# A change to a kernel

A Trainium2 kernel in raw Bass. Each change is traced through the code before it is run; then its result is given, and at the end why.

## The inputs

From the reference program:

~~~python
kernel_name = 'mk_prb_d2_jaxref_r4_de5c35'
~~~

The reference program's inputs, by name, type and shape:

~~~text
L0_attn_x: float32 [8, 512, 256]
L0_attn_Wq: float32 [256, 1024]
L0_attn_Wk: float32 [256, 1024]
L0_attn_Wv: float32 [256, 1024]
L0_attn_Wproj: float32 [1024, 256]
L0_attn_q_rms_w: float32 [64]
L0_attn_k_rms_w: float32 [64]
L0_attn_omega: float32 [16]
L0_attn_u: float32 [16, 64]
L0_ffn_gate_w: float32 [32, 256]
L0_ffn_gate_b: float32 [32]
L0_ffn_w1: float32 [32, 257, 1024]
L0_ffn_w2: float32 [32, 1025, 256]
L1_attn_W_K: float32 [256, 256]
L1_attn_W_V: float32 [256, 256]
L1_attn_W1: float32 [64, 256]
L1_attn_W2: float32 [256, 64]
L1_attn_m1: float32 [64, 256]
L1_attn_m2: float32 [256, 64]
L1_ffn_router_w: float32 [16, 256]
L1_ffn_router_b: float32 [16]
L1_ffn_w1: float32 [1024, 256]
L1_ffn_b1: float32 [1024]
L1_ffn_w2: float32 [256, 1024]
L1_ffn_b2: float32 [256]
~~~

## The kernel

This version passes the check below. Parts that the changes do not touch are left out, as marked.

~~~python
import math
from collections import namedtuple
from contextlib import ExitStack
import concourse.bass as bass
import concourse.mybir as mybir
F32 = mybir.dt.float32
F32R = mybir.dt.float32r
U32 = mybir.dt.uint32
ALU = mybir.AluOpType
ACT = mybir.ActivationFunctionType
AX = mybir.AxisListType
P = 128
# ... lines 13 to 15 left out
class Signal:
    def __init__(self, ctx, nc, name, per, unit=1):
        self.per, self.unit = per, unit
        self.sem = ctx.enter_context(nc.semaphore(name))
    def at(self, turn, n=None):
        n = self.per if n is None else n
        return max(turn * (self.per * self.unit) + n * self.unit, 0)
# ... lines 23 to 25 left out
        self.sem = ctx.enter_context(nc.semaphore(name))
# ... lines 27 to 30 left out
def share(nc, ctx, name, *sets):
    out, most = [], 0
    for tiles in sets:
# ... lines 34 to 36 left out
    ctx.enter_context(nc.sbuf_tensor(name, [P, most], F32))
# ... lines 38 to 41 left out
def build(nc, t, out):
    x_in = t["L0_attn_x"]
    B, T, C = x_in.shape
    NT = T // P
# ... lines 46 to 49 left out
    F = t["L0_ffn_w1"].shape[2]
# ... lines 51 to 55 left out
    GRP = P // E
# ... lines 57 to 63 left out
    with ExitStack() as whole:
        def sb_in(ctx):
            return lambda name, shape, dt=F32: ctx.enter_context(nc.sbuf_tensor(name, shape, dt))
        def banks(ctx, n, name):
            return [ctx.enter_context(nc.psum_tensor(f"{name}{i}", [P, 512], F32)) for i in range(n)]
        sb = sb_in(whole)
        ident = sb("ident", [P, P])
        merged = sb("merged", [P, KC, E, B])
        half = sb("half", [P, 16])
        carrier = whole.enter_context(nc.semaphore("carrier"))
        with ExitStack() as ctx, nc.Block() as block:
            s_zero = ctx.enter_context(nc.semaphore("s_zero"))
            @block.gpsimd
            def _(eng):
                eng.memset(ident[:, :], 0.0).then_inc(s_zero, 1)
                eng.memset(half[:, :], -0.5)
                eng.wait_ge(s_zero, 1)
                eng.affine_select(out=ident[:, :], in_=ident[:, :], compare_op=ALU.not_equal, fill=1.0,
                                  base=0, pattern=[[-1, P]], channel_multiplier=1)
        g = dict(nc=nc, B=B, T=T, C=C, NT=NT, KC=KC, H=H, D=D, HP=HP, E=E, F=F, NB=NB, HC=HC, M1=M1, TOPK=TOPK, GRP=GRP,
                 sb_in=sb_in, banks=banks, ident=ident, merged=merged, half=half, carrier=carrier,
# ... lines 85 to 91 left out
    KC, HP, NT, T, C, H, D = (g[k] for k in ("KC", "HP", "NT", "T", "C", "H", "D"))
# ... lines 93 to 133 left out
def route_tokens(nc, t, g):
    B, T, C, NT, KC, E, H, D = (g[k] for k in ("B", "T", "C", "NT", "KC", "E", "H", "D"))
    ident, merged, half = g["ident"], g["merged"], g["half"]
# ... lines 137 to 142 left out
    with ExitStack() as ctx:
# ... lines 144 to 200 left out
        with nc.Block() as block:
            @block.sync
            def _(eng):
                def get(b):
                    eng.dma_start(x[b % SLOTS][:, :, :], t["L0_attn_x"][b].rearrange("(n p) c -> p n c", p=P)).then_inc(load[b % SLOTS].sem, 16)
                get(0)
                eng.dma_start(gate_in[:, :], t["L0_ffn_gate_w"]).then_inc(gate_load.sem, 16)
                eng.dma_start(gate_b[:, :], t["L0_ffn_gate_b"].unsqueeze(1)).then_inc(gate_load.sem, 16)
                get(1)
                get(2)
# ... lines 211 to 218 left out
                for b in range(B):
                    put(b)
                    if b + 3 < B:
                        eng.wait_ge(xn_done.sem, xn_done.at(b))
                        get(b + 3)
# ... lines 224 to 230 left out
            def _(eng):
                eng.wait_ge(gate_load.sem, gate_load.at(0))
                for k in range(KC):
                    m = eng.transpose(bP[:, k * E:(k + 1) * E], gate_in[:, k * P:(k + 1) * P], ident[0:E, 0:E])
                m.then_inc(gate_t.sem, 1)
                def turn_x(b):
                    eng.wait_ge(lo_done.sem, lo_done.at(b - 2))
                    eng.wait_ge(xn_done.sem, xn_done.at(b))
                    for k in range(KC):
                        for n in range(NT):
                            m = eng.transpose(bT[b % 2][k][:, n * P:(n + 1) * P], xn[b % SLOTS][:, n, k * P:(k + 1) * P], ident[:, :])
                        m.then_inc(pe_xT.sem, 1)
                def gate(b):
# ... lines 244 to 247 left out
                    for k in range(KC):
                        eng.wait_ge(lo_done.sem, lo_done.at(b, k + 1))
                        for w, a in ((gT_hi, x_lo), (gT_lo, x_hi), (gT_hi, x_hi)):
                            m = eng.matmul(bL[0:E, :], w[:, k, :], a[:, k, :], start=start,
                                           stop=(k == KC - 1 and w is gT_hi and a is x_hi))
                            start = False
                    m.then_inc(pe_gate.sem, 1)
                def turn_pick(b):
                    eng.wait_ge(pick_done.sem, pick_done.at(b))
                    eng.wait_ge(pickT_done.sem, pickT_done.at(b - 1))
                    for n in range(NT):
                        m = eng.transpose(bP[:, n * E:(n + 1) * E], pick[:, b % 2, n * P:(n + 1) * P], ident[0:E, 0:E])
# ... lines 260 to 353 left out
            def _(eng):
                def power(b):
# ... lines 356 to 358 left out
                    eng.tensor_tensor(rstd[:, u, :], var[:, u, :], half[:, 0:NT], ALU.pow).then_inc(rstd_done.sem, 1)
# ... lines 360 to 390 left out
                for b in range(B):
# ... lines 392 to 395 left out
                    if b == 2:
                        eng.wait_ge(u_max.sem, u_max.at(0))
                        eng.tensor_tensor(ss[:, :], ss[:, :], half[:, 0:H], ALU.pow).then_inc(u_rs.sem, 1)
# ... lines 399 to 500 left out
def attend(nc, t, out, g):
    B, T, C, NT, KC, H, D, HP, E, F, GRP = (g[k] for k in (
        "B", "T", "C", "NT", "KC", "H", "D", "HP", "E", "F", "GRP"))
    merged, eo_d = g["merged"], g["eo_d"]
    FW = F // GRP
    NF = FW // P
    NTURN = B * HP
# ... lines 508 to 510 left out
    ident = g["ident"]
# ... lines 512 to 519 left out
    with ExitStack() as ctx:
# ... lines 521 to 532 left out
        shift32 = sb("shift32", [P, NT, 2])
        qT = sb("qT", [P, T])
        kT = sb("kT", [P, T])
        scores, hidden = share(
            nc, ctx, "area_p",
            tuple((f"prob{u}{h}", [P, off[NT]], F32) for u in range(2) for h in range(2)) + (
                ("probT0", [P, off[NT]], F32), ("probT1", [P, off[NT]], F32), ("v", [P, 3, NT, P], F32)),
            (("hT_hi", [P, HC, T], F32R), ("hT_lo", [P, HC, T], F32R), ("mem", [M1 + 1, T], F32)))
        prob = [[scores[f"prob{u}{h}"] for h in range(2)] for u in range(2)]
        probT = [scores[f"probT{h}"] for h in range(2)]
        v = scores["v"]
        low = sb("low", [P, 2 * NT])
        den = sb("dens", [P, 2 * NT])
        rec = sb("rec", [P, 2 * NT])
        area_y = sb("area_y", [P, HP * T])
        yT = area_y[:, :].rearrange("p (h n) -> p h n", h=HP)
        xr = sb("xr", [P, NT, C])
        lnv = sb("lnv", [P, NT * 4])
        r0 = sb("r0", [P, NT * 4])
        nw = sb("nw", [P, NT * 4])
        area_w1 = sb("area_w1", [P, KC * F])
        w1 = area_w1[:, :].rearrange("p (k f) -> p k f", k=KC)
        bias1 = sb("bias1", [P, FW])
        area_w2 = sb("area_w2", [P, GRP * NF * C])
        w2 = area_w2[:, :].rearrange("p (j c) -> p j c", j=GRP * NF)
        hid = sb("hid", [P, 2, FW])
        hidT = sb("hidT", [P, NF, P])
        eo = sb("eo", [P, C])
# ... lines 561 to 570 stand in the diff
        w1_load, w2_load, eo_store = ev("w1_load", 1, 16), ev("w2_load", 1, 16), ev("eo_store", 1, 16)
        bias1_load, bias2_load, biased = ev("bias1_load", GRP, 16), ev("bias2_load", 1, 16), ev("biased", 1)
        pe_q, pe_t, pe_s, pe_y, pe_o = ev("pe_q", NT), ev("pe_t", 3), ev("pe_s", 8), ev("pe_y", 1), ev("pe_o", 4)
        pe_p0, pe_p1 = ev("pe_p0", 3), ev("pe_p1", 3)
        pe_h, pe_hT, pe_eo = ev("pe_h", 1), ev("pe_hT", 1), ev("pe_eo", 1)
        raw_A, squared, r0_done, gate_exp = ev("raw_A", NT - 1), ev("squared", 1), ev("r0_done", 2), ev("gate_exp", 2)
        kT_done, kaug_done, exp_done = ev("kT_done", 1), ev("kaug_done", 1), ev("p_exp", 8)
        pt0_A, pt1_A, y_done, hid_done = ev("pt0_A", 2), ev("pt1_A", 2), ev("y_done", 1), ev("hid_done", 1)
        raw_D, ssd, newton, norm_done = ev("raw_D", 1), ev("ssd", 2), ev("newton", 3), ev("norm_done", 1)
        gate_in, gate_g, qT_done, maxed = ev("gate_in", 2), ev("gate_g", 1), ev("qT_done", 1), ev("maxed", 8)
        rec_done, p_done, pt0_D, pt1_D = ev("rec_done", 2), ev("p_done", 2), ev("pt0_D", 1), ev("pt1_D", 1)
        o_done, hidT_done, eo_done = ev("o_done", 4), ev("hidT_done", 1), ev("eo_done", 1)
        aug_done, v_done = ev("aug_done", 6), ev("v_done", 1)
        tok_done = ev("tok_done", 1)
        pe_prep = ev("pe_prep", 1)
        prep_hi, prep_done, spread_set, prepared = ev("prep_hi", 1), ev("prep_done", 1), ev("spread_set", 4), ev("prepared", 1)
        def begins_in(s):
            return 2 * (s // 4) + s % 4 if s < NTURN and s % 4 < 2 else None
        def ends_in(s):
            return 2 * (s // 4) + s % 4 - 2 if s < NTURN and s % 4 >= 2 else None
        l2 = g["l2_weights"]
        up_hi, up_lo, downT_hi, downT_lo = (l2[k] for k in ("up_hi", "up_lo", "downT_hi", "downT_lo"))
        readT_hi, readT_lo, spread, shutT = (l2[k] for k in ("readT_hi", "readT_lo", "spread", "shutT"))
        sp, m1T, rT, number = (l2[k] for k in ("sp", "m1T", "rT", "number"))
        jobs = [((m1T[:, :, :],), M1, [m1n[:, k * P:(k + 1) * P] for k in range(KC)]),
                ((rT[:, :, :],), NB, [rn[:, k * P:(k + 1) * P] for k in range(KC)]),
                ((backT[0:M1, :],), P, [m2n[:, k, :] for k in range(KC)])]
        for k in range(KC):
# ... lines 599 to 606 left out
        def filled(n):
            dst, width, srcs = jobs[n]
            rows, cols = dst[0].shape[0], width * len(srcs or (0,) * KC)
            view = bQ[n % 2][0:rows, 0:cols]
            return view.rearrange("p (a b) -> p a b", b=dst[0].shape[2]) if len(dst[0].shape) == 3 else view
        jobs_at = {(NTURN - 2, 0): (0, 1), (NTURN - 2, 1): (2, 3), (NTURN - 2, 2): (4,), (NTURN - 2, 3): (5,),
                   (NTURN - 1, 0): (6,), (NTURN - 1, 1): (7,), (NTURN - 1, 2): (8,), (NTURN - 1, 3): (9,),
                   (NTURN, 0): (10,), (NTURN, 1): (11,)}
        second = second_layer(nc, t, out, dict(
            g, ctx=ctx, up_hi=up_hi, up_lo=up_lo, downT_hi=downT_hi, downT_lo=downT_lo, readT_hi=readT_hi, readT_lo=readT_lo,
            spread=spread, shutT=shutT, rT=rT, number=number, area_raw=area_raw, area_sq=area_sq, hidden=hidden,
            area_y=area_y, area_w1=area_w1, area_w2=area_w2, bF=bS[0:2], bR=bS[2], bU=bQ, bD=bR[0:2], bMem=bR[2],
            x1_stored=xr_store, prepared=prepared))
        with nc.Block() as block:
            @block.sync
            def _(eng):
# ... lines 623 to 626 left out
                def load_w1(m):
# ... lines 628 to 630 left out
                    for j in range(GRP):
                        eng.dma_start(bias1[j * E:(j + 1) * E, :], t["L0_ffn_w1"][m, C, j * FW:(j + 1) * FW].partition_broadcast(E)).then_inc(
                            bias1_load.sem, 16)
                def load_w2(m):
                    eng.wait_ge(pe_eo.sem, pe_eo.at(m - 1))
# ... lines 636 to 656 left out
                for s in range(NTURN + 1):
                    b = s // HP
                    if begins_in(s) is not None and begins_in(s) + 1 < E:
# ... lines 660 to 671 left out
                    if ends_in(s) is not None:
                        store_eo(ends_in(s))
                        if ends_in(s) + 1 < E:
                            load_w2(ends_in(s) + 1)
# ... lines 676 to 687 left out
            def _(eng):
                def project(j, n):
                    if n == 0:
                        eng.wait_ge(xT_load[(j // HP) % 2].sem, xT_load[(j // HP) % 2].at(j // HP // 2 - 1))
                        eng.wait_ge(raw_A.sem, raw_A.at(j - 1, 2))
                    elif n == 1:
                        eng.wait_ge(raw_A.sem, raw_A.at(j - 1, 3))
                    elif n == 2:
                        eng.wait_ge(raw_D.sem, raw_D.at(j))
                    else:
                        eng.wait_ge(raw_A.sem, raw_A.at(j, 1))
                    start = True
                    for k in range(KC):
                        for a, w in ((xT_lo, w_hi), (xT_hi, w_lo), (xT_hi, w_hi)):
                            m = eng.matmul(bQ[n % 2][:, 0:W], a[:, (j // HP) % 2, k, n * P:(n + 1) * P], w[:, k, j % HP, :],
                                           start=start, stop=(k == KC - 1 and a is xT_hi and w is w_hi))
                            start = False
                    m.then_inc(pe_q.sem, 1)
                def scores(c):
                    for h in range(2):
                        i, at = place[c, h]
                        rows = slice(h * D, (h + 1) * D)
                        eng.matmul(bS[i][:, at:at + (c + 1) * P], qT[rows, c * P:(c + 1) * P], kT[rows, 0:(c + 1) * P],
                                   start=True, stop=False)
                    for h in range(2):
                        i, at = place[c, h]
                        rows = slice(h * D, (h + 1) * D)
                        m = eng.matmul(bS[i][:, at:at + (c + 1) * P], qaug[rows, c * P:(c + 1) * P],
                                       kaug[rows, 0:(c + 1) * P], start=False, stop=True)
# ... lines 717 to 733 stand in the diff
                    for n in range(NT):
                        m = eng.transpose(bR[0][:, n * P:(n + 1) * P], qkn[:, n, 0:P], ident[:, :])
                    m.then_inc(pe_t.sem, 1)
                def turn_k(j):
                    for n in range(NT):
                        m = eng.transpose(bR[1][:, n * P:(n + 1) * P], qkn[:, n, P:2 * P], ident[:, :])
                    m.then_inc(pe_t.sem, 1)
                def turn_aug(j):
                    eng.wait_ge(aug_done.sem, aug_done.at(j))
                    eng.wait_ge(y_done.sem, y_done.at(j - 2))
                    for n in range(NT):
                        m = eng.transpose(bR[2][0:AG, n * P:(n + 1) * P], ag[:, n, :].bitcast(F32), ident[:, :])
                    m.then_inc(pe_t.sem, 1)
                def turn_p(s, h, i):
                    chunks, pe_p = ((0,), (1,), (2, 3))[i], (pe_p0, pe_p1)[h]
                    at = 0
                    for kc in chunks:
                        for c in range(kc, NT):
                            m = eng.transpose(bR[i][:, at:at + P],
                                              prob[s % 2][h][:, off[c] + kc * P:off[c] + (kc + 1) * P], ident[:, :])
                            at += P
                    m.then_inc(pe_p.sem, 1)
                def turn_p0(s):
                    eng.wait_ge(p_done.sem, p_done.at(s, 1))
                    for i in range(3):
                        turn_p(s, 0, i)
                def turn_p1(s):
                    eng.wait_ge(p_done.sem, p_done.at(s, 2))
                    eng.wait_ge(pt0_A.sem, pt0_A.at(s, 1))
                    turn_p(s, 1, 0)
                    eng.wait_ge(pt0_D.sem, pt0_D.at(s))
                    turn_p(s, 1, 1)
                    eng.wait_ge(pt0_A.sem, pt0_A.at(s, 2))
                    turn_p(s, 1, 2)
                def values(s):
                    eng.wait_ge(v_done.sem, v_done.at(s))
                    eng.wait_ge(pt1_D.sem, pt1_D.at(s))
                    eng.wait_ge(pt1_A.sem, pt1_A.at(s))
                    for kc in range(NT):
                        for h in range(2):
                            m = eng.matmul(bY[h * D:(h + 1) * D, kc * P:T], v[:, s % 3, kc, h * D:(h + 1) * D],
                                           probT[h][:, offT[kc]:offT[kc + 1]], start=(kc == 0), stop=(kc == NT - 1))
                    m.then_inc(pe_y.sem, 1)
                def hidden(m, s):
                    eng.wait_ge(maxed.sem, maxed.at(s, 4))
                    eng.wait_ge(tok_done.sem, tok_done.at(m))
                    eng.wait_ge(w1_load.sem, w1_load.at(m))
                    for k in range(KC):
                        for j in range(GRP):
                            p = eng.matmul(bX[j * E:(j + 1) * E, 0:FW], tok[:, k, :], w1[:, k, j * FW:(j + 1) * FW],
# ... lines 784 to 795 stand in the diff
                        for j in range(GRP):
                            p = eng.matmul(bX[j * E:(j + 1) * E, 0:C], hidT[:, f, j * E:(j + 1) * E],
                                           w2[:, j * NF + f, :], start=(f == 0), stop=(f == NF - 1))
                    p.then_inc(pe_eo.sem, 1)
                def output(b, n):
                    if n == 0:
                        eng.wait_ge(y_done.sem, y_done.at(b * HP + HP - 1))
                    if n >= 2:
                        eng.wait_ge(o_done.sem, o_done.at(b, n - 1))
                    elif b < B - 1:
                        eng.wait_ge(raw_A.sem, raw_A.at(b * HP + HP + 2, n + 2))
                    else:
                        eng.wait_ge(prep_done.sem, prep_done.at(len(jobs) - 1))
                    for h in range(HP):
                        m = eng.matmul(bQ[n % 2][:, 0:C], yT[:, h, n * P:(n + 1) * P], w_proj[:, h, :],
                                       start=(h == 0), stop=(h == HP - 1))
                    m.then_inc(pe_o.sem, 1)
                def prepare(s, slot):
                    for n in jobs_at.get((s, slot), ()):
                        dst, width, srcs = jobs[n]
                        if n == 0:
                            eng.wait_ge(g["l1_load"], 9 * 16)
                            eng.wait_ge(raw_A.sem, raw_A.at(NTURN - 1))
                        eng.wait_ge(prep_done.sem, prep_done.at(n - 2))
                        if srcs is None:
                            for k in range(KC):
                                for kk in range(KC):
                                    m = eng.matmul(bQ[n % 2][:, k * M1:(k + 1) * M1], wk[:, kk, k * P:(k + 1) * P],
                                                   m1T[:, kk, :], start=(kk == 0), stop=(kk == KC - 1))
                        else:
                            for i, src in enumerate(srcs):
                                rows, cols = src.shape
                                m = eng.transpose(bQ[n % 2][0:cols, i * width:(i + 1) * width], src, ident[0:rows, 0:rows])
                        m.then_inc(pe_prep.sem, 1)
                for j in range(2):
                    for n in range(NT):
                        project(j, n)
                turn_q(0)
                turn_k(0)
                turn_aug(0)
                for s in range(NTURN + 1):
                    if s < NTURN:
                        eng.wait_ge(qT_done.sem, qT_done.at(s))
                        eng.wait_ge(kT_done.sem, kT_done.at(s))
                        eng.wait_ge(kaug_done.sem, kaug_done.at(s))
                        scores_3(s)
                    else:
                        eng.wait_ge(y_done.sem, y_done.at(s - 2))
                    if s > 0:
                        turn_p0(s - 1)
                    if s + 2 < NTURN:
# ... lines 847 to 867 stand in the diff
                    if s + 1 < NTURN:
# ... lines 869 to 876 stand in the diff
                    if 0 < s < NTURN and s % HP == 0:
                        for n in range(NT):
                            output(s // HP - 1, n)
                second.tensor(eng, lambda n: output(B - 1, n))
            @block.scalar
            def _(eng):
                eng.preload_act_table_set("natural_log_exp_and_others")
                def take_raw(j, n):
                    eng.wait_ge(pe_q.sem, pe_q.at(j, n + 1))
                    if n == 1:
                        eng.wait_ge(v_done.sem, v_done.at(j - 2))
                        eng.wait_ge(norm_done.sem, norm_done.at(j - 2))
                        eng.wait_ge(gate_in.sem, gate_in.at(j - 2))
                    eng.activation(raw[:, j % 2, n, :], bQ[n % 2][:, 0:W], ACT.Copy).then_inc(raw_A.sem, 1)
                def square(j):
                    eng.wait_ge(raw_A.sem, raw_A.at(j))
                    eng.wait_ge(raw_D.sem, raw_D.at(j))
                    eng.wait_ge(ssd.sem, ssd.at(j - 1, 1))
                    eng.activation(sq[:, :, :], raw[:, j % 2, :, 0:2 * P], ACT.Square).then_inc(squared.sem, 1)
                def rsqrt(j):
                    eng.wait_ge(ssd.sem, ssd.at(j))
                    eng.activation(lnv[:, :], ss[:, :], ACT.Ln).then_inc(r0_done.sem, 1)
                    eng.wait_ge(newton.sem, newton.at(j - 1))
                    eng.wait_ge(r0_done.sem, r0_done.at(j, 1))
                    eng.activation(r0[:, :], lnv[:, :], ACT.Exp, scale=-0.5).then_inc(r0_done.sem, 1)
                def gate(j):
                    eng.wait_ge(gate_in.sem, gate_in.at(j))
                    eng.wait_ge(gate_g.sem, gate_g.at(j - 1))
# ... lines 905 to 907 left out
                def copy_k(j):
                    eng.wait_ge(pe_s.sem, pe_s.at(j - 1))
# ... lines 910 to 914 left out
                def exps(s, c):
                    if c == NT - 1:
                        eng.wait_ge(rec_done.sem, rec_done.at(s - 1))
                    for h in range(2):
                        i = order.index((c, h))
                        eng.wait_ge(maxed.sem, maxed.at(s, i + 1))
                        sl = prob[s % 2][h][:, off[c]:off[c + 1]]
                        eng.activation(sl, sl, ACT.Exp, scale=-1.0, bias=low[:, i:i + 1],
                                       accum_out=den[:, i:i + 1]).then_inc(exp_done.sem, 1)
                def copy_p(s, h, i):
                    pe_p, done = (pe_p0, pe_p1)[h], (pt0_A, pt1_A)[h]
                    if h == 0 and i == 0:
                        eng.wait_ge(pe_y.sem, pe_y.at(s - 1))
                    eng.wait_ge(pe_p.sem, pe_p.at(s, i + 1))
                    x, y = segT[i]
                    eng.activation(probT[h][:, x:y], bR[i][:, 0:y - x], ACT.Copy).then_inc(done.sem, 1)
                def copy_y(s):
                    eng.wait_ge(pe_o.sem, pe_o.at(s // HP - 1))
                    eng.wait_ge(pe_y.sem, pe_y.at(s))
                    eng.activation(yT[:, s % HP, :], bY[:, :], ACT.Copy).then_inc(y_done.sem, 1)
                def gelu(pair):
                    eng.wait_ge(biased.sem, biased.at(2 * pair + 1))
                    eng.activation(hid[:, :, :], hid[:, :, :], ACT.Gelu).then_inc(hid_done.sem, 1)
                    eng.preload_act_table_set("natural_log_exp_and_others")
                def prepare(s, slot):
                    for n in jobs_at.get((s, slot), ()):
                        if n in wide:
                            eng.wait_ge(pe_prep.sem, pe_prep.at(n))
                            eng.activation(jobs[n][0][0], filled(n), ACT.Copy).then_inc(prep_hi.sem, 1)
                for j in range(2):
                    for n in range(1, NT):
                        take_raw(j, n)
                    if j == 0:
                        square(0)
                        rsqrt(0)
                        gate(0)
                copy_k(0)
                copy_aug(0)
# ... lines 953 to 985 stand in the diff
                        copy_k(s + 1)
                        copy_aug(s + 1)
                    if s + 2 < NTURN:
                        take_raw(s + 2, 3)
                    prepare(s, 3)
                second.scalar(eng)
            @block.vector
            def _(eng):
                def take_raw(j):
                    eng.wait_ge(pe_q.sem, pe_q.at(j, 1))
                    eng.wait_ge(v_done.sem, v_done.at(j - 2))
                    eng.wait_ge(squared.sem, squared.at(j - 2))
                    eng.tensor_copy(raw[:, j % 2, 0, :], bQ[0][:, 0:W]).then_inc(raw_D.sem, 1)
                def mean_square(j):
                    eng.wait_ge(squared.sem, squared.at(j))
                    eng.tensor_reduce(ss[:, :], sq[:, :, :].rearrange("p n (i d) -> p (n i) d", d=D), AX.X,
                                      ALU.add).then_inc(ssd.sem, 1)
                    eng.wait_ge(ssd.sem, ssd.at(j, 1))
                    eng.tensor_scalar(ss[:, :], ss[:, :], 1.0 / D, EPS, ALU.mult, ALU.add).then_inc(ssd.sem, 1)
                def newton_step(j):
                    eng.wait_ge(r0_done.sem, r0_done.at(j))
                    eng.scalar_tensor_tensor(nw[:, :], r0[:, :], -0.5, r0[:, :], ALU.mult, ALU.mult).then_inc(newton.sem, 1)
                    eng.wait_ge(newton.sem, newton.at(j, 1))
                    eng.tensor_tensor(nw[:, :], nw[:, :], ss[:, :], ALU.mult).then_inc(newton.sem, 1)
                    eng.wait_ge(newton.sem, newton.at(j, 2))
                    eng.scalar_tensor_tensor(rs[:, :, :].rearrange("p n i -> p (n i)"), nw[:, :], 1.5,
                                             r0[:, :], ALU.add, ALU.mult).then_inc(newton.sem, 1)
                def gate_input(j):
                    eng.wait_ge(newton.sem, newton.at(j))
                    eng.wait_ge(raw_A.sem, raw_A.at(j))
                    eng.wait_ge(gate_exp.sem, gate_exp.at(j - 1))
                    eng.wait_ge(aug_done.sem, aug_done.at(j - 1, 1))
                    eng.tensor_tensor(gl[:, :, :], raw[:, j % 2, :, 3 * P:W], rs[:, :, 2:4], ALU.mult).then_inc(gate_in.sem, 1)
                    eng.wait_ge(gate_in.sem, gate_in.at(j, 1))
                    eng.scalar_tensor_tensor(ge[:, :, :], gl[:, :, :], -1.0, gl[:, :, :], ALU.mult, ALU.min).then_inc(gate_in.sem, 1)
                def gate(j):
                    eng.wait_ge(gate_exp.sem, gate_exp.at(j))
                    eng.scalar_tensor_tensor(gl[:, :, :], gl[:, :, :], 0.0, gp[:, :, :], ALU.max, ALU.add).then_inc(gate_g.sem, 1)
                def norm(j):
                    eng.wait_ge(pe_t.sem, pe_t.at(j - 1, 2))
                    eng.tensor_tensor(
                        qkn[:, :, :].rearrange("p n (i d) -> p n i d", d=D),
                        raw[:, j % 2, :, 0:2 * P].rearrange("p n (i d) -> p n i d", d=D),
                        rs[:, :, :].unsqueeze(3).to_broadcast([P, NT, 4, D]), ALU.mult).then_inc(norm_done.sem, 1)
                def copy_q(j):
                    eng.wait_ge(pe_s.sem, pe_s.at(j - 1))
                    eng.wait_ge(pe_t.sem, pe_t.at(j, 1))
                    eng.tensor_scalar(qT[:, :], bR[0][:, :], q_scale[:, 0:1], None, ALU.mult).then_inc(qT_done.sem, 1)
                def lows(s, c):
                    if c == NT - 1:
                        eng.wait_ge(pe_p1.sem, pe_p1.at(s - 2))
                        eng.wait_ge(exp_done.sem, exp_done.at(s - 1))
# ... lines 1038 to 1044 stand in the diff
                            accum_out=low[:, k:k + 1]).then_inc(maxed.sem, 1)
                def divide(s, half):
                    eng.wait_ge(exp_done.sem, exp_done.at(s, 4 * half + 4))
# ... lines 1048 to 1054 stand in the diff
                        if half == 1:
                            p.then_inc(p_done.sem, 1)
                def copy_p(s, h):
                    pe_p, done = (pe_p0, pe_p1)[h], (pt0_D, pt1_D)[h]
                    if h == 0:
                        eng.wait_ge(pe_y.sem, pe_y.at(s - 1))
# ... lines 1061 to 1070 stand in the diff
                    eng.wait_ge(pe_hT.sem, pe_hT.at(m - 2))
                    eng.tensor_tensor(hid[:, m % 2, :], bX[:, 0:FW], bias1[:, :], ALU.add).then_inc(biased.sem, 1)
# ... lines 1073 to 1079 stand in the diff
                    eng.wait_ge(bias2_load.sem, bias2_load.at(m))
                    eng.tensor_tensor(eo[:, :], bX[:, 0:C], bias2[:, :], ALU.add).then_inc(eo_done.sem, 1)
                def output(b, n):
                    eng.wait_ge(xr_load.sem, xr_load.at(b))
                    eng.wait_ge(pe_o.sem, pe_o.at(b, n + 1))
                    eng.tensor_tensor(xr[:, n, :], bQ[n % 2][:, 0:C], xr[:, n, :], ALU.add).then_inc(o_done.sem, 1)
                def prepare(s, slot):
                    for n in jobs_at.get((s, slot), ()):
                        dst = jobs[n][0]
                        eng.wait_ge(pe_prep.sem, pe_prep.at(n))
                        if n in wide:
                            eng.wait_ge(prep_hi.sem, prep_hi.at(wide.index(n)))
                            eng.tensor_tensor(dst[1], filled(n), dst[0].bitcast(F32), ALU.subtract).then_inc(prep_done.sem, 1)
                        else:
                            eng.tensor_copy(dst[0], filled(n)).then_inc(prep_done.sem, 1)
                    if (s, slot) == (NTURN, 1):
                        eng.wait_ge(prep_done.sem, prep_done.at(len(jobs) - 1))
                        for part in (readT_hi, readT_lo):
                            eng.tensor_scalar(part[:, :, M1:P], up_lo[:, :, 0, M1:P].bitcast(F32), 0.0, None, ALU.mult)
                        eng.wait_ge(spread_set.sem, spread_set.at(0))
                        eng.tensor_copy(spread[:, :, :], sp[:, :, :]).then_inc(prepared.sem, 1)
                take_raw(0)
                mean_square(0)
                newton_step(0)
                gate_input(0)
                norm(0)
                gate(0)
                take_raw(1)
                copy_q(0)
                for s in range(NTURN + 1):
                    if s < NTURN:
                        lows(s, 3)
                    if s > 0:
                        copy_p(s - 1, 0)
                    if s + 2 < NTURN:
                        take_raw(s + 2)
# ... lines 1116 to 1125 stand in the diff
                        norm(s + 1)
                        gate(s + 1)
# ... lines 1128 to 1140 stand in the diff
                    if s < NTURN:
                        divide(s, 1)
                    if ends_in(s) is not None:
                        copy_expert_output(ends_in(s))
                    prepare(s, 3)
                    if 0 < s < NTURN and s % HP == 0:
                        for n in range(NT):
                            output(s // HP - 1, n)
                second.vector(eng, lambda n: output(B - 1, n))
            @block.gpsimd
            def _(eng):
                def augment(j):
                    hp = j % HP
                    eng.wait_ge(gate_g.sem, gate_g.at(j))
                    eng.wait_ge(pe_t.sem, pe_t.at(j - 1, 3))
                    eng.tensor_tensor(slope32[:, :, :], gl[:, :, :],
                                      omega[:, hp * 2:hp * 2 + 2].unsqueeze(1).to_broadcast([P, NT, 2]),
                                      ALU.mult).then_inc(aug_done.sem, 1)
                    eng.wait_ge(aug_done.sem, aug_done.at(j, 1))
                    eng.tensor_tensor(shift32[:, :, :], slope32[:, :, :],
                                      pos[:, :].unsqueeze(2).to_broadcast([P, NT, 2]), ALU.mult).then_inc(aug_done.sem, 1)
                    eng.tensor_copy(ag[:, :, 0:AG:D], slope32[:, :, :]).then_inc(aug_done.sem, 1)
                    eng.wait_ge(aug_done.sem, aug_done.at(j, 3))
                    eng.tensor_tensor(ag[:, :, 1:AG:D], slope32[:, :, :], ag[:, :, 0:AG:D].bitcast(F32),
                                      ALU.subtract).then_inc(aug_done.sem, 1)
                    eng.tensor_copy(ag[:, :, 2:AG:D], shift32[:, :, :]).then_inc(aug_done.sem, 1)
                    eng.wait_ge(aug_done.sem, aug_done.at(j, 5))
                    eng.tensor_tensor(ag[:, :, 3:AG:D], shift32[:, :, :], ag[:, :, 2:AG:D].bitcast(F32),
                                      ALU.subtract).then_inc(aug_done.sem, 1)
                def take_v(j):
                    eng.wait_ge(raw_A.sem, raw_A.at(j))
                    eng.wait_ge(raw_D.sem, raw_D.at(j))
# ... lines 1173 to 1179 left out
                for s in range(NTURN):
                    if begins_in(s) is not None:
# ... lines 1182 to 1198 left out
def second_layer(nc, t, out, g):
    B, T, C, NT, KC, E, NB, HC, M1, TOPK, GRP, F = (g[k] for k in (
        "B", "T", "C", "NT", "KC", "E", "NB", "HC", "M1", "TOPK", "GRP", "F"))
    ident, half, pick_d, x1_d, eo_d, ctx = (g[k] for k in ("ident", "half", "pick_d", "x1_d", "eo_d", "ctx"))
# ... lines 1203 to 1222 left out
    at = 0
# ... lines 1224 to 1271 left out
    def tensor(eng, output):
# ... lines 1273 to 1281 left out
        def turn_x(b):
            eng.wait_ge(xn_done.sem, xn_done.at(b))
            eng.wait_ge(x1_done.sem, x1_done.at(b))
            for k in range(KC):
                for n in range(NT):
                    m = eng.transpose(bF[k][:, n * P:(n + 1) * P], xn[:, n, k * P:(k + 1) * P], ident[:, :])
# ... lines 1288 to 1296 left out
        def turn_shut(b):
            eng.wait_ge(shut_done.sem, shut_done.at(b))
            for n in range(NT):
                m = eng.transpose(bF[0][0:NB, n * P:(n + 1) * P], shut[:, n, :], ident[:, :])
            m.then_inc(pe_shut.sem, pe_shut.unit)
        def product(b, bank, hi, lo, first, done):
            start = first
            for k in range(KC):
                for w, x in ((lo, xT_hi), (hi, xT_lo), (hi, xT_hi)):
                    m = eng.matmul(bank[:, :], w[:, k, :], x[:, b % 2, k, :], start=start,
                                   stop=(k == KC - 1 and w is hi and x is xT_hi))
# ... lines 1308 to 1314 left out
        def up(b, hs):
            for h in hs:
                if h == 0:
                    eng.wait_ge(relu_done.sem, relu_done.at(b - 1, HC - 1))
                elif h == 1:
# ... lines 1320 to 1324 left out
        def down(b, ns):
            for n in ns:
# ... lines 1327 to 1333 left out
                for h in range(HC):
# ... lines 1335 to 1337 left out
                    for part, w in ((hT_lo, downT_hi), (hT_hi, downT_lo), (hT_hi, downT_hi)):
                        m = eng.matmul(o, part[:, h, n * P:(n + 1) * P], w[:, h, :], start=False,
                                       stop=(h == HC - 1 and part is hT_hi and w is downT_hi))
# ... lines 1341 to 1401 left out
    def gpsimd(eng):
        eng.memset(mem[M1:M1 + 1, :], 1.0).then_inc(mem_one.sem, mem_one.unit)
        eng.wait_ge(mem_one.sem, mem_one.at(0))
        for b in range(0, B):
            eng.wait_ge(var_done.sem, var_done.at(b))
            eng.wait_ge(xn_done.sem, xn_done.at(b - 1))
            eng.tensor_tensor(rstd[:, :], var[:, :], half[:, 0:NT], ALU.pow).then_inc(rstd_done.sem, rstd_done.unit)
# ... lines 1409 to 1521 left out
~~~

## The check

Each version is built for the chip and then run in the instruction-level simulator with its race detector on. The run must end, and the outputs must be finite and agree with the reference within bounds. A version can fail by a data race, a semaphore race, a deadlock, NaN or inf, wrong values, a read of memory that it has not written, or a refusal by the build. The simulator fills memory that was never written with NaN and refuses most reads of bytes that still belong to an earlier tile.

## Change 1, to the kernel above

~~~diff
--- before.py
+++ after.py
@@ -561,10 +561,11 @@
         bank = g["banks"](ctx, 8, "at")
         bQ, bR, bS = bank[0:2], bank[2:5], bank[5:8]
         bY = bR[2]
-        bX = bS[0]
-        order = [(c, h) for c in reversed(range(NT)) for h in range(2)]
-        place = {(3, 0): (0, 0), (3, 1): (1, 0), (2, 0): (2, 0), (2, 1): (0, 0),
-                 (1, 0): (1, 0), (1, 1): (2, 0), (0, 0): (1, 2 * P), (0, 1): (2, 2 * P)}
+        bX = bS[2]
+        bS = bS + [bQ[0]]
+        order = [(c, h) for c in (3, 1, 2, 0) for h in range(2)]
+        place = {(3, 0): (0, 0), (3, 1): (1, 0), (1, 0): (2, 0), (1, 1): (3, 0),
+                 (2, 0): (1, 0), (2, 1): (0, 0), (0, 0): (1, 3 * P), (0, 1): (0, 3 * P)}
         ev = lambda name, per, unit=1: Signal(ctx, nc, name, per, unit)
         xr_load, xr_store = ev("xr_load", 1, 16), ev("xr_store", 1, 16)
         xT_load = [ev(f"xT_load{u}", 2, 16) for u in range(2)]
@@ -717,17 +718,20 @@
                         m.then_inc(pe_s.sem, 1)
                 def scores_3(s):
                     eng.wait_ge(maxed.sem, maxed.at(s - 1))
+                    scores(3)
+                def scores_210(s):
                     if begins_in(s - 1) is not None:
                         eng.wait_ge(biased.sem, biased.at(begins_in(s - 1)))
                     if s > 1 and ends_in(s - 1) is not None:
                         eng.wait_ge(eo_done.sem, eo_done.at(ends_in(s - 1)))
-                    scores(3)
-                def scores_2(s):
-                    eng.wait_ge(maxed.sem, maxed.at(s, 1))
+                    eng.wait_ge(raw_D.sem, raw_D.at(s + 2 if s + 2 < NTURN else NTURN - 1))
+                    for n in jobs_at.get((s, 1), ()):
+                        eng.wait_ge(prep_done.sem, prep_done.at(n))
+                    scores(1)
+                    eng.wait_ge(maxed.sem, maxed.at(s, 2))
+                    if ends_in(s) is not None:
+                        eng.wait_ge(hidT_done.sem, hidT_done.at(ends_in(s)))
                     scores(2)
-                def scores_10(s):
-                    eng.wait_ge(maxed.sem, maxed.at(s, 3))
-                    scores(1)
                     scores(0)
                 def turn_q(j):
                     eng.wait_ge(norm_done.sem, norm_done.at(j))
@@ -784,12 +788,13 @@
                                            start=(k == 0), stop=(k == KC - 1))
                     p.then_inc(pe_h.sem, 1)
                 def turn_hidden(m, s):
-                    eng.wait_ge(maxed.sem, maxed.at(s, 4))
+                    eng.wait_ge(maxed.sem, maxed.at(s, 1))
                     eng.wait_ge(hid_done.sem, hid_done.at(m // 2))
                     for f in range(NF):
-                        p = eng.transpose(bX[:, f * P:(f + 1) * P], hid[:, m % 2, f * P:(f + 1) * P], ident[:, :])
+                        p = eng.transpose(bS[0][:, f * P:(f + 1) * P], hid[:, m % 2, f * P:(f + 1) * P], ident[:, :])
                     p.then_inc(pe_hT.sem, 1)
-                def expert_output(m):
+                def expert_output(m, s):
+                    eng.wait_ge(maxed.sem, maxed.at(s, 4))
                     eng.wait_ge(hidT_done.sem, hidT_done.at(m))
                     eng.wait_ge(w2_load.sem, w2_load.at(m))
                     for f in range(NF):
@@ -847,21 +852,23 @@
                         eng.wait_ge(o_done.sem, o_done.at((s - 1) // HP - 1))
                         project(s + 2, 0)
                     prepare(s, 0)
-                    if s < NTURN:
-                        scores_2(s)
                     if s > 0:
                         turn_p1(s - 1)
+                    if ends_in(s) is not None:
+                        turn_hidden(ends_in(s), s)
                     if s + 2 < NTURN:
                         project(s + 2, 1)
                     prepare(s, 1)
                     if s < NTURN:
-                        scores_10(s)
+                        scores_210(s)
+                    if s > 0:
+                        values(s - 1)
                     if begins_in(s) is not None:
                         hidden(begins_in(s), s)
                     if ends_in(s) is not None:
-                        turn_hidden(ends_in(s), s)
-                    if s > 0:
-                        values(s - 1)
+                        expert_output(ends_in(s), s)
+                    if s < NTURN:
+                        eng.wait_ge(maxed.sem, maxed.at(s, 4))
                     if s + 2 < NTURN:
                         project(s + 2, 2)
                     prepare(s, 2)
@@ -869,8 +876,6 @@
                         turn_q(s + 1)
                         turn_k(s + 1)
                         turn_aug(s + 1)
-                    if ends_in(s) is not None:
-                        expert_output(ends_in(s))
                     if s + 2 < NTURN:
                         project(s + 2, 3)
                     prepare(s, 3)
@@ -953,33 +958,33 @@
                 for s in range(NTURN + 1):
                     if s + 1 < NTURN:
                         square(s + 1)
-                    if s % 4 == 2:
-                        gelu(s // 4)
                     if s > 0:
                         copy_p(s - 1, 0, 0)
                         copy_p(s - 1, 0, 2)
+                    if s % 4 == 2:
+                        gelu(s // 4)
+                    elif s < NTURN:
+                        exps(s, 3)
                     prepare(s, 0)
-                    if s < NTURN:
-                        exps(s, 3)
-                    if s + 1 < NTURN:
-                        rsqrt(s + 1)
-                    if s < NTURN:
-                        exps(s, 2)
                     if s > 0:
                         copy_p(s - 1, 1, 0)
                         copy_p(s - 1, 1, 2)
+                    if s + 1 < NTURN:
+                        rsqrt(s + 1)
+                    if s % 4 == 2:
+                        exps(s, 3)
                     prepare(s, 1)
+                    if s + 2 < NTURN:
+                        take_raw(s + 2, 1)
                     if s + 1 < NTURN:
                         gate(s + 1)
-                    if s + 2 < NTURN:
-                        take_raw(s + 2, 1)
                     if s < NTURN:
                         exps(s, 1)
+                        exps(s, 2)
+                        exps(s, 0)
                     if s > 0:
                         copy_y(s - 1)
                     prepare(s, 2)
-                    if s < NTURN:
-                        exps(s, 0)
                     if s + 2 < NTURN:
                         take_raw(s + 2, 2)
                     if s + 1 < NTURN:
@@ -1038,7 +1043,7 @@
                     for h in range(2):
                         i, at = place[c, h]
                         k = order.index((c, h))
-                        eng.wait_ge(pe_s.sem, pe_s.at(s, 8 if c < 2 else k + 1))
+                        eng.wait_ge(pe_s.sem, pe_s.at(s, {3: k + 1, 1: k + 1, 2: 8, 0: 8}[c]))
                         eng.tensor_tensor_reduce(
                             out=prob[s % 2][h][:, off[c]:off[c + 1]], in0=bS[i][:, at:at + (c + 1) * P],
                             in1=mask[:, (NT - 1 - c) * P:T], scale=-1.0, scalar=-LOWEST, op0=ALU.add, op1=ALU.min,
@@ -1048,7 +1053,7 @@
                     eng.reciprocal(rec[:, 4 * half:4 * half + 4], den[:, 4 * half:4 * half + 4]).then_inc(rec_done.sem, 1)
                     eng.wait_ge(rec_done.sem, rec_done.at(s, half + 1))
                     for h in range(2):
-                        for c in ((3, 2), (1, 0))[half]:
+                        for c in ((3, 1), (2, 0))[half]:
                             k = order.index((c, h))
                             sl = prob[s % 2][h][:, off[c]:off[c + 1]]
                             p = eng.tensor_scalar(sl, sl, rec[:, k:k + 1], None, ALU.mult)
@@ -1061,10 +1066,6 @@
                     eng.wait_ge(pe_p.sem, pe_p.at(s, 2))
                     x, y = segT[1]
                     eng.tensor_copy(probT[h][:, x:y], bR[1][:, 0:y - x]).then_inc(done.sem, 1)
-                def copy_hidden(m):
-                    eng.wait_ge(pe_hT.sem, pe_hT.at(m))
-                    eng.wait_ge(pe_eo.sem, pe_eo.at(m - 1))
-                    eng.tensor_copy(hidT[:, :, :], bQ[1][:, 0:FW].rearrange("p (f q) -> p f q", f=NF)).then_inc(hidT_done.sem, 1)
                 def add_bias(m):
                     eng.wait_ge(bias1_load.sem, bias1_load.at(m))
                     eng.wait_ge(pe_h.sem, pe_h.at(m))
@@ -1073,7 +1074,7 @@
                 def copy_hidden(m):
                     eng.wait_ge(pe_hT.sem, pe_hT.at(m))
                     eng.wait_ge(pe_eo.sem, pe_eo.at(m - 1))
-                    eng.tensor_copy(hidT[:, :, :], bX[:, 0:FW].rearrange("p (f q) -> p f q", f=NF)).then_inc(hidT_done.sem, 1)
+                    eng.tensor_copy(hidT[:, :, :], bS[0][:, 0:FW].rearrange("p (f q) -> p f q", f=NF)).then_inc(hidT_done.sem, 1)
                 def copy_expert_output(m):
                     eng.wait_ge(pe_eo.sem, pe_eo.at(m))
                     eng.wait_ge(eo_store.sem, eo_store.at(m - 1))
@@ -1116,10 +1117,10 @@
                     if s + 1 < NTURN:
                         mean_square(s + 1)
                     prepare(s, 0)
-                    if s < NTURN:
-                        lows(s, 2)
                     if s > 0:
                         copy_p(s - 1, 1)
+                    if ends_in(s) is not None:
+                        copy_hidden(ends_in(s))
                     if s + 1 < NTURN:
                         newton_step(s + 1)
                         gate_input(s + 1)
@@ -1128,13 +1129,12 @@
                     prepare(s, 1)
                     if s < NTURN:
                         lows(s, 1)
+                        lows(s, 2)
                         lows(s, 0)
+                    if s < NTURN:
+                        divide(s, 0)
                     if begins_in(s) is not None:
                         add_bias(begins_in(s))
-                    if ends_in(s) is not None:
-                        copy_hidden(ends_in(s))
-                    if s < NTURN:
-                        divide(s, 0)
                     prepare(s, 2)
                     if s + 1 < NTURN:
                         copy_q(s + 1)
~~~

### Trace

1. The diff in order.
   - `bX` moves from `bS[0]` to `bS[2]`; `bS` gains `bQ[0]` as index 3; `order` becomes c = 3, 1, 2, 0; `place` is redrawn.
   - `scores_3` loses the `biased`/`eo_done` waits; `scores_210` gets them, plus waits on `raw_D`, `prep_done`, `maxed`, `hidT_done`.
   - `turn_hidden` writes `bS[0]` after `maxed.at(s, 1)`; `expert_output` takes `s` and waits on `maxed.at(s, 4)`.
   - The tensor loop moves `turn_hidden`, `values` and `expert_output`, and adds a `maxed.at(s, 4)` wait before `project(s + 2, 2)`.
   - The scalar loop moves `gelu`, `exps`, `rsqrt`, `take_raw(s + 2, 1)`.
   - Vector: wait counts in `lows`, pairs in `divide`, a shadowed `copy_hidden` dropped, `copy_hidden` reads `bS[0]`, loop reordered.

2. Shapes of `place`, with NT = 4. (3,0) fills bank 0 and (3,1) bank 1, 512 columns each. (1,0) takes 256 columns of `bS[2]`, (1,1) 256 of `bQ[0]`. (2,0) takes columns 0-383 of bank 1 and (0,0) takes 384-511; (2,1) and (0,1) do the same in bank 0. All fit. The list still serves `bF=bS[0:2], bR=bS[2]`, since index 3 is appended.

3. Does a start flag wipe an open group? `scores(2)` opens and closes (2,0) in bank 1 and (2,1) in bank 0 before `scores(0)` starts in those banks. The Trainium skill's PSUM page says a first matmul clears the bank's bits, not its data, so finished columns survive. Row tiles: (2,0) and (0,0) in bank 1 both use rows 0-63, and (2,1) and (0,1) in bank 0 both use rows 64-127. No two row tiles meet in a bank without a wait: (3,1) to (2,0) has `maxed.at(s, 2)` between.

4. Index agreement. `pe_s` counts 1, 2 for c = 3, then 3, 4 for c = 1, 5, 6 for c = 2, 7, 8 for c = 0. `lows` waits for k + 1 on c = 3 and 1, where each half has its own bank, and for 8 on c = 2 and 0, which share banks 0 and 1. Vector runs `lows` 3, 1, 2, 0, so `maxed` counts follow `order`. `exps` runs 3, 1, 2, 0, also in the `s % 4 == 2` branch, so `exp_done` 4 means c = 3 and 1. `divide(s, 0)` takes `(3, 1)` with k 0-3 and half 1 takes `(2, 0)` with k 4-7. The columns of `low`, `den`, `rec` agree.

5. `bQ[0]` in an ordinary trip, s = 5. `project(7, 0)` writes it after `raw_A.at(6, 2)`. Vector drains it in `take_raw(7)`. `scores_210(5)` waits `raw_D.at(7)` = 8, then (1,1) lands. `lows(5, 1)` reads it and raises `maxed` to 4 of the turn. Could `project(7, 2)` overwrite too soon? The added `eng.wait_ge(maxed.sem, maxed.at(s, 4))` stands directly before it. Scalar then drains, and `project(8, 0)` waits `raw_A.at(7, 2)`. `output(b, 0)` waits `raw_A` of turn s + 2, count 2; the following projection waits `o_done`. At s = 0 the wait is `raw_D.at(2)` = 3, met by takes 0, 1, 2.

6. The last trips. At s = NTURN-2 job 0 waits `raw_A.at(NTURN - 1)`; jobs 0 and 2 use `bQ[0]`. `scores_210` waits `prep_done.at(3)` = 4, so all four jobs are read out. Job 4 follows the `maxed.at(s, 4)` wait. At s = NTURN-1 jobs 6 and 7 are waited for by count 8, and job 8 follows `maxed` again. At s = NTURN no scores are issued.

7. `bS[2]` with the experts. `hidden(m, s)` waits `maxed.at(s, 4)`, so (1,0) has been read. `add_bias` raises `biased`, and `scores_210(s + 1)` waits for it before `scores(1)`. `expert_output` waits `maxed.at(s, 4)` and `hidT_done`; `scores_210(s + 1)` waits `eo_done`. Moving these waits out of `scores_3` is sound because banks 0 and 1 no longer hold `bX`. For s = 0, `begins_in(-1)` has remainder 3 and gives None; `s > 1` guards the other.

8. `bS[0]` for the hidden transpose. It is written after `scores_3(s)` and `maxed.at(s, 1)`, so (3,0) is read. `copy_hidden` reads it and raises `hidT_done`, which `scores_210` awaits before `scores(2)` writes (2,1). (3,1) in bank 1 is covered by `maxed.at(s, 2)`. Overwriting `hidT` is held by `pe_eo.at(m - 1)`.

9. Hand-over to the second layer: can `bR=bS[2]` be written while the last `copy_expert_output` reads? That copy precedes `copy_p(NTURN - 1, 0)` on the in-order Vector queue, and `turn_p1(NTURN - 1)` waits `pt0_D`. `second.tensor` follows. For banks 0 and 1, `p_done` covers the last `lows`.

10. Deadlock, s = 2. Tensor: `scores_3`, `turn_p0(1)`, `project(4, 0)`, `turn_p1(1)`, `turn_hidden(0)`. Scalar: `square(3)`, two copies of half 0, `gelu(0)` needing `biased.at(1)` from trip 1, then copies of half 1, `rsqrt(3)`, `exps(2, 3)`. Vector: `lows(2, 3)`, `copy_p(1, 0)`, `take_raw(4)`, `mean_square(3)`, `copy_p(1, 1)`, `copy_hidden(0)`, `newton_step(3)`. `turn_p1` needs only earlier copies and p values; `turn_hidden` needs `gelu`, which precedes the half-1 copies; `rsqrt` needs `mean_square`, already past. No ring.

11. `take_raw(s + 2, 1)` now precedes `gate(s + 1)` on Scalar. Its `pe_q` count comes from `project(s + 2, 1)`, which needs `raw_A.at(s + 1, 3)` from the trip before. Its `v_done.at(s)` comes from Pool lines partly left out. Could those need `gate_g.at(s + 1)`? Vector's `take_raw(s + 2)` already waits `v_done.at(s)` ahead of Vector's own `gate(s + 1)`, an order the diff leaves alone in a version that ran, so that dependency is not there. `norm_done.at(s)` and `gate_in.at(s)` date from trip s - 1.

12. `values(s - 1)` keeps its waits on `pt1_A` and `pt1_D`, and remains ahead of `turn_q`, `turn_k` and `turn_aug`, which reuse `bR`. `copy_y` now follows all `exps`; these need only scores already issued, so `turn_aug`'s `y_done.at(s - 1)` is met. In the final preparations Vector's `gate(NTURN - 1)` waits for Scalar's gate, which follows Scalar's `prepare(s, 1)`; that one needs only transposes of jobs 2 and 3, held by `prep_done` of jobs 0 and 1, already given.

13. `prob` reuse: `lows(s, 3)` is first in each trip and waits `pe_p1.at(s - 2)` and `exp_done.at(s - 1)`; the other `lows` follow it on the same queue. `exps(s, 3)` is Scalar's first write of `den` in the turn and waits `rec_done.at(s - 1)`. That guards the change of order.

14. Weighing. No fault was found. The riskiest new access is (1,1) in `bQ[0]`, shared with projections, jobs and outputs. It is closed on entry by the `raw_D` and `prep_done` waits and on exit by `maxed.at(s, 4)` before `project(s + 2, 2)`. What remains open are the left-out Pool and sync lines. The forecast is that this version should pass.

Verdict before the run: it passes the check (chance of passing: 86 in 100).

### Result

The version passed the check. It also gave the right result on a Trainium2 chip.

## Why change 1 passed

A near version failed with a data race:

~~~text
PsumBankConflict: PSUM bank conflict (core 0): PE WRITE(at7) and the earlier PE WRITE(at7) both use PSUM bank 7, partitions 0-31, and nothing orders them: the earlier instruction is PE instruction #287 and engine PE is only synchronized with PE instructions through #270. PSUM collision: two Tensor Engine matmuls from different row tiles (stationary operands at SBUF partitions 0 and 64, tiling mode 64x128) write the same PSUM bank quadrant (partitions 0-127 and 0-127) without ordering. The PE array runs different row tiles of one tiling mode concurrently; on trn2 this is NRT error 1004 (PSUM_COLLISION) at 4 or more fp32 columns per matmul and silently wrong sums at 1-2 columns.
[cut]
~~~

From that version to this one:

~~~diff
--- before.py
+++ after.py
@@ -563,6 +563,7 @@
         bY = bR[2]
         bX = bS[2]
+        bS = bS + [bQ[0]]
         order = [(c, h) for c in (3, 1, 2, 0) for h in range(2)]
-        place = {(3, 0): (0, 0), (3, 1): (1, 0), (1, 0): (2, 0), (1, 1): (2, 2 * P),
+        place = {(3, 0): (0, 0), (3, 1): (1, 0), (1, 0): (2, 0), (1, 1): (3, 0),
                  (2, 0): (1, 0), (2, 1): (0, 0), (0, 0): (1, 3 * P), (0, 1): (0, 3 * P)}
         ev = lambda name, per, unit=1: Signal(ctx, nc, name, per, unit)
@@ -724,4 +725,7 @@
                     if s > 1 and ends_in(s - 1) is not None:
                         eng.wait_ge(eo_done.sem, eo_done.at(ends_in(s - 1)))
+                    eng.wait_ge(raw_D.sem, raw_D.at(s + 2 if s + 2 < NTURN else NTURN - 1))
+                    for n in jobs_at.get((s, 1), ()):
+                        eng.wait_ge(prep_done.sem, prep_done.at(n))
                     scores(1)
                     eng.wait_ge(maxed.sem, maxed.at(s, 2))
@@ -864,4 +868,6 @@
                     if ends_in(s) is not None:
                         expert_output(ends_in(s), s)
+                    if s < NTURN:
+                        eng.wait_ge(maxed.sem, maxed.at(s, 4))
                     if s + 2 < NTURN:
                         project(s + 2, 2)
@@ -1038,5 +1044,5 @@
                         i, at = place[c, h]
                         k = order.index((c, h))
-                        eng.wait_ge(pe_s.sem, pe_s.at(s, {3: k + 1, 1: 4, 2: 8, 0: 8}[c]))
+                        eng.wait_ge(pe_s.sem, pe_s.at(s, {3: k + 1, 1: k + 1, 2: 8, 0: 8}[c]))
                         eng.tensor_tensor_reduce(
                             out=prob[s % 2][h][:, off[c]:off[c + 1]], in0=bS[i][:, at:at + (c + 1) * P],
~~~

The easiest place to break was `scores(1)`. Its two halves issue back to back with no wait between them, from rows 0-63 and 64-127 of `qT` and `kT`. `(1, 0): (2, 0), (1, 1): (3, 0)` puts them in different banks, `bS[2]` and `bQ[0]`.

The near version had `(1, 1): (2, 2 * P)`. Both halves then wrote `bS[2]`, which is `bank[7]`, the `at7` of the message. The columns were disjoint, but the message names row tiles at SBUF partitions 0 and 64 writing one bank without ordering. The colliding pair is likely the h = 0 and h = 1 matmuls of `scores(1)`; the message numbers only #287. The rule stands in the message and on the Trainium skill's PSUM page: row tiles of one tiling mode may not write one bank × quadrant at once.

Banks 0 and 1 are safe because (2,0) and (0,0) share rows, as do (2,1) and (0,1), and `maxed.at(s, 2)` separates them from c = 3.

The borrowed bank has to be guarded on both sides: by `raw_D` and `prep_done` before `scores(1)`, and by `maxed.at(s, 4)` before `project(s + 2, 2)`. The added `maxed` line repeats a wait, because every trip with s < NTURN runs `hidden` or `expert_output` just before it, and both already wait for `maxed.at(s, 4)`. No run shown here borrows the bank without these guards.

The trace in hindsight. Steps 2 to 4 decided it: (1,0) and (1,1) lie in separate banks, banks 0 and 1 pair scores of the same rows, and c = 3 is separated from c = 2 by a wait. Steps 5 and 6 close the reuse of `bQ[0]`; their counts recount as 8, 3, 4 and 8. Step 11 rested partly on left-out Pool lines and on the old version having run. The pass settles that doubt and step 10's deadlock question for the simulated run, and the chip run gave the right result as well.

To carry over. When PSUM score blocks are repacked, check for each bank which stationary row ranges write it between two waits, since disjoint columns do not separate row tiles. If a block is moved to a borrowed bank, check the drain before it and the read-out before the owner's next write.
